# Graph network layer: edge messages, sums per node, update and normalisation

A Trainium2 kernel in raw Bass, and a series of changes to it. Each change is traced through the code, then its result is given.

The 212500 edges are cut into 208 pairs of eight 128-edge tiles (the last pair holds 532 edges), and the buffers of a pair rotate through four slots. For each pair, Pool gathers source rows into `gath` (the first six pairs gather raw features instead), the scalar engine copies a window of destination rows into `rhs`, and the vector engine builds one-hot matrices. The tensor engine runs `pre`, `summing` and `window` in a skewed schedule and raises `pe_steps` once per step. The vector engine adds the gathered rows in `add_gathered` and each pair's sums to a ring in `add_sums`; finished chunks of nodes then pass through the update and normalisation stages. Counting semaphores such as `pe_steps`, `hsum_made`, `rhs_made` and `added` order the engines, and a general path serves inputs that do not fit the windows.

## The inputs

The reference program's inputs, by name, type and shape:

~~~text
x: float32 [12500, 64]
src: int32 [212500]
dst: int32 [212500]
edge_attr_32: float32 [212500, 32]
L0_gnn_mW1: float32 [160, 128]
L0_gnn_mb1: float32 [128]
L0_gnn_mW2: float32 [128, 64]
L0_gnn_mb2: float32 [64]
L0_gnn_uW1: float32 [128, 128]
L0_gnn_ub1: float32 [128]
L0_gnn_uW2: float32 [128, 64]
L0_gnn_ub2: float32 [64]
~~~

## The kernel

This version passes the check below. Parts that the changes do not touch are left out, as marked.

~~~python
from contextlib import ExitStack
from itertools import count as count_up
import concourse.bass as bass
from concourse import mybir
F32 = mybir.dt.float32
I32 = mybir.dt.int32
U8 = mybir.dt.uint8
ALU = mybir.AluOpType
ACT = mybir.ActivationFunctionType
AX_X = mybir.AxisListType.X
P = 128
N, E = 12500, 212500
D, DE, H = 64, 32, 128
EPS = 1e-5
TILES = 4
GE = TILES * P
PT = 2 * TILES
PW = PT * P
NG = -(-E // GE)
PAIRS = -(-E // PW)
SLOTS = 4
ITERS = PAIRS // SLOTS
LAST_PAIR = PAIRS - 1
LAST_COUNT = E - LAST_PAIR * PW
TAIL = LAST_COUNT - GE
ET = -(-E // P)
WIN = P - DE
WMAX = N - WIN
NC = 256
NP = NC // 2
CHUNKS = N // NC
LAST = (N - CHUNKS * NC) // 2
LAG = 6
ENDS = CHUNKS + 1 - (ITERS - LAG)
TURN = 8
RING = TURN * NC
DEG = 96
BLOCKS = CHUNKS + 1
PLACE_MAX = N - 1 + CHUNKS * NC
XZ = (BLOCKS - 1) * 2 * NC + 2 * NC + N - CHUNKS * NC
HIGH = (1 << 14) - NC
NEAR_END = PAIRS - 3
XC = PT * P
XN = N // XC
XLAST = (N - XN * XC) // 4
XL = 2
TABLE = [(q, P if q < XN else XLAST) for q in range(XN + 1)]
RAW = 6
FIRST = RAW + 1
PREP = 3
TWOS = 10
DFIRST = 6 * SLOTS
SI, SR = LAST_PAIR // 3, 3
ZEROS_ACT = (1, 3)
ZEROS_DVE = (0, 2, 4, 5, 6)
Q_FITS = 7
Q_WEIGHTS = 8
Q_DST = 4
Q_PAIRS = 8
X_AFTER = {0: 3, 1: 4, 3: 5, 5: 6}
ONES = 100
UPD, Y, SQUARES, SCALE, STORE, PUT = 0, 1, 2, 3, 4, 5
STAGES = ((UPD,), (Y,), (SQUARES,), (SCALE, PUT))
EARLY = 16
COL_FROM = 11
COL_EVERY = 2
COL_TILE = PT - 1
COL_ACT = 60
COL_LOADS = (12, 16, 12, 12, 8)
COL_DVE = 32
COL_GROUP = 6
DVE_FROM = COL_ACT
assert sum(COL_LOADS) == COL_ACT and all(n % 4 == 0 for n in COL_LOADS)
WORD = 4
COL_MADE = 6
BASE = 16512 + NC * WORD
TAB = (PAIRS + 2) // 2
LAST_ROWS = TILES - 1
LAST_TILES = ((LAST_ROWS, P), (TILES, TAIL))
GR = H + 1
SUM_ROWS = -(-(N + P) // P) * P
# ... lines 82 to 87 left out
def gnn_kernel(nc, x, xT, srcT, dst, dstT, edgeT, mW1, mb1, mW2T, mb2, uW1, ub1, uW2, ub2, out):
    table_src = nc.dram_tensor("table_src", (N, H), F32, kind="Internal").ap()
    table_dst = nc.dram_tensor("table_dst", (N, H), F32, kind="Internal").ap()
    sums_d = nc.dram_tensor("sums_d", (SUM_ROWS, GR), F32, kind="Internal").ap()
    with ExitStack() as ctx:
        def sb(name, shape, dt=F32):
            return ctx.enter_context(nc.sbuf_tensor(name, shape, dt))
        def pb(name, shape):
            return ctx.enter_context(nc.psum_tensor(name, shape, F32))
        def sem(name):
            return ctx.enter_context(nc.semaphore(name))
# ... lines 99 to 106 left out
        ring_i = both_i[DE:DE + 1, :]
        idx_all = sb("idx_all", [P, PAIRS * PT], I32)
        raw_x = sb("raw_x", [P, RAW - SLOTS, PT, D])
        gath = sb("gath", [P, SLOTS, PW])
        onehot = sb("onehot", [P, SLOTS, PT * WIN])
        lhs = sb("lhs", [P, SLOTS, PW])
        rhs = sb("rhs", [P, SLOTS, H])
        xwin = sb("xwin", [D + 1, SLOTS, WIN])
        hid = sb("hid", [P, SLOTS, PW])
        deg = sb("deg", [P, SLOTS])
        place = sb("place", [P, PAIRS])
        lane = sb("lane", [P, 1])
        col_f = sb("col_f", [P, 2 * TAB])
        col_tab = sb("col_tab", [P, 2, P], I32)
        col_x = sb("col_x", [D, SLOTS, P])
        root = sb("root", [P, 1])
        ident = sb("ident", [P, P])
        iota = sb("iota", [P, WIN])
        ones = sb("ones", [P, P])
# ... lines 126 to 268 left out
        block = ctx.enter_context(nc.Block())
        def after(eng, s, value):
            if not isinstance(value, int) or value > 0:
                eng.wait_ge(s, value)
        def let(eng):
            eng.sem_inc(passed, 1)
        def cols(start, count):
            return slice(start, start + count) if isinstance(start, int) else bass.ds(start, count)
        def spot(n):
            return n + n // NC * NC + NC
        def chunk(c, count):
            return cols(c * 2 * NC + NC, count)
        def sums_of(c, count):
            return cols(c * 2 * NC, count)
        def pair(it, k, back=0):
            it, k = it + (k - back) // SLOTS, (k - back) % SLOTS
            p = it * SLOTS + k
            return None if isinstance(p, int) and not 0 <= p < PAIRS else (p, it, k)
        def is_last(p):
            return isinstance(p, int) and p == LAST_PAIR
        def hot(k, j, m):
            return onehot[0:m, k, j * WIN:(j + 1) * WIN]
        def win(p, k):
            at = 2 * P + (p // 2 * P if isinstance(p, int) and p < PREP else 0)
            return ps_sum[(k + 1) % 2][0:WIN, at:at + P]
        def parts(p):
            return ((0, TILES, P), (TILES, 1, TAIL)) if is_last(p) else ((0, PT, P),)
        def tiles_of(p):
            return [(first + j, m) for first, t, m in parts(p) for j in range(t)]
        def rows_of(p):
            return LAST_ROWS if is_last(p) else PT
        def count_of(p):
            return LAST_COUNT if is_last(p) else PW
        def steps_for_pre(p):
            return 0 if isinstance(p, int) and p < 0 else p + 2 if is_raw(p) else p
        def steps_for_sum(p):
            return 0 if isinstance(p, int) and p < 0 else p + 3
        def steps_for_window(p):
            return p - 2
# ... lines 308 to 314 left out
            def end(i, stage):
                c = ITERS - LAG + i
                node(c, stage, NP if c < CHUNKS else LAST, i)
# ... lines 318 to 340 left out
        def is_raw(p):
            return isinstance(p, int) and p < RAW
        def raw(r, j):
            return hid[:, r, j * D:(j + 1) * D] if r < SLOTS else raw_x[:, r - SLOTS, j, :]
        def has_cols(p):
            return COL_FROM <= p < PAIRS and (p - COL_FROM) % COL_EVERY == 0
        def col_tile(p):
            return LAST_ROWS if is_last(p) else COL_TILE
        def gathers_of(p):
            return rows_of(p) if is_last(p) else PT - has_cols(p)
        def got(p):
            return 16 * sum(gathers_of(q) for q in range(RAW, p + 1) if q % SLOTS == p % SLOTS)
        def col_batches(p):
            return sum(has_cols(q) for q in range(COL_FROM, p + 1))
        def col_before(p):
            return next((q for q in range(p - SLOTS, COL_FROM - 1, -SLOTS) if has_cols(q)), None)
        def first_cols(p):
            return has_cols(p) and col_before(p) is None
        def zeroed_before(p):
            return sum(first_cols(q) for q in range(p + 1))
        def two_of(p):
            return 16 * len([q for q in range(TWOS, p + 1, 2) if q // 2 % 2 == p // 2 % 2])
        def edges_here(eng, p, it, k):
            eng.wait_ge(edge_in[k], it * 16 + 16) if p < TWOS else eng.wait_ge(edge_two_in[k // 2], two_of(p))
        def dst_here(eng, p, it, k):
            eng.wait_ge(dst_b_in[k], it * 16 + 16) if p < TWOS else eng.wait_ge(dst_two_in[k // 2], two_of(p))
        col_regs = count_up()
        def load_regs(eng, p, start, count):
            row, half = p % TAB, p // TAB
            regs = [eng.alloc_register(f"col{next(col_regs)}") for n in range(count)]
            for n in range(0, count, 32):
                eng.load(regs[n:n + 32], col_tab[row:row + 1, half, start + n:start + min(n + 32, count)])
            return regs
        def column(eng, reg):
            at = eng.snap(reg, donate=True, min_val=BASE, max_val=BASE + PLACE_MAX * WORD, out_of_modulus=WORD)
            return xz[0:D, NC:XZ].bitcast(U8)[:, bass.ds(at - BASE, WORD)].bitcast(F32)
        def copy_batch(eng, copy, k, start, regs):
            for n in range(0, len(regs), COL_GROUP):
                of = [column(eng, reg) for reg in regs[n:n + COL_GROUP]]
                for col in of:
                    eng.lower_ap(col)
                for j, col in enumerate(of):
                    ins = copy(col_x[:, k, start + n + j:start + n + j + 1], col)
            return ins
        def two_columns(eng, first, second):
            def wide(reg, start):
                low = BASE - (NC - start) * WORD
                at = eng.snap(reg, donate=True, min_val=low, max_val=low + PLACE_MAX * WORD, out_of_modulus=WORD)
                return xz[0:D, start:XZ].bitcast(U8)[:, bass.ds(at - low, (NC + 1) * WORD)].bitcast(I32)[:, ::NC]
            return wide(first, NC), wide(second, 0)
# ... lines 391 to 394 left out
                    for col in two:
                        nc.vector.lower_ap(col)
                for j, (first, second) in enumerate(of):
                    at = start + n + 2 * j
                    ins = nc.vector.tensor_tensor(to[:, at:at + 2].bitcast(I32), first, second, ALU.bitwise_or)
            return ins
        def wait_cols(eng, p):
            if p == COL_FROM:
                eng.wait_ge(cols_tabled, 6)
            if col_before(p) is not None:
                eng.wait_ge(pe_steps, steps_for_pre(col_before(p)))
            let(eng)
        def src_by_tile(p, j, m):
            return bass.IndirectOffsetOnAxis(ap=idx_all[0:m, p * PT + j:p * PT + j + 1], axis=0)
        HALVES = (slice(0, DFIRST * PT), slice(DFIRST * PT, NG * TILES))
        def free(c, slot):
            return c - slot if isinstance(c, int) else c
        def all_nodes(eng, node, looped=True):
            for c in range(1 if looped else CHUNKS):
                for k in range(UPD, STORE + 1):
                    node(c, k, NP)
# ... lines 416 to 419 left out
            for k in range(UPD, STORE + 1):
                node(CHUNKS, k, LAST)
        def tiles(eng, tile):
            tile(0, P)
            with eng.Fori(1, ET - 1) as t:
                tile(t, P)
            tile(ET - 1, E - (ET - 1) * P)
        def blocks(eng, part):
            part(0, P)
            with eng.Fori(1, N // P) as b:
                part(b, P)
            part(N // P, N % P)
        def stored(eng, phase):
            for k in range(SLOTS):
                eng.wait_ge(rows_stored[phase][k], 16 * sum(q % SLOTS == k for q, _ in TABLE))
        def blocks_of(i):
            return slice(i * XL * XC // NC, min((i + 1) * XL * XC // NC, BLOCKS))
# ... lines 437 to 454 left out
        def _(sp):
            def load_dst(half):
                at = HALVES[half]
                sp.dma_start(dst_i[:, at], dstT[:, at]).then_inc(dst_in[half], 16)
            def load_pair(p, it, k):
                count = count_of(p)
                after(sp, pe_steps, steps_for_pre(p - SLOTS))
                sp.dma_start(lhs[WIN:P, k, 0:count], edgeT[:, cols(p * PW, count)]).then_inc(edge_in[k], 16)
                here = dst[cols(p * PW, count)].rearrange("(a n) -> a n", a=1)
                sp.dma_start(dst_t[0:WIN, k, 0:count], here.broadcast_to([WIN, count])).then_inc(dst_b_in[k], 16)
            def load_two(p, it, k):
                count = count_of(p) + count_of(p + 1)
                sp.wait_ge(pe_steps, steps_for_pre(p + 1 - SLOTS))
                to = lhs[WIN:P, k:k + 2, :].rearrange("p s n -> p (s n)")[:, 0:count]
                sp.dma_start(to, edgeT[:, cols(p * PW, count)]).then_inc(edge_two_in[k // 2], 16)
                here = dst[cols(p * PW, count)].rearrange("(a n) -> a n", a=1)
                to = dst_t[0:WIN, k:k + 2, :].rearrange("p s n -> p (s n)")[:, 0:count]
                sp.dma_start(to, here.broadcast_to([WIN, count])).then_inc(dst_two_in[k // 2], 16)
            win_regs = []
            def load_window(p, it, k):
# ... lines 475 to 517 left out
            def step(it, k):
                if isinstance(it, int) and (it, k) == (0, 1):
                    load_dst(1)
                if (it, k) == (0, 2):
                    sp.dma_start(idx_all[:, EARLY * PT:], srcT[:, EARLY * PT:PAIRS * PT]).then_inc(idx_last_in, 16)
                if pair(it, k, -SLOTS):
                    load_window(*pair(it, k, -SLOTS))
                later = pair(it, k, -PREP)
                if later and later[0] < TWOS:
                    load_pair(*later)
                elif later and later[0] % 2 == 0:
                    load_two(*later)
# ... lines 530 to 534 left out
            with sp.Else():
                for p in range(PREP):
                    sp.wait_ge(edge_in[p], 16)
                    sp.wait_ge(dst_b_in[p], 16)
                    sp.wait_ge(win_in[p], 16)
                sp.wait_ge(win_in[PREP], 16)
                sp.wait_ge(idx_rest_in, 16)
                sp.wait_ge(onehot_made, 2)
                sp.wait_ge(lhs_made, 2)
                sp.dma_start(mb1b, mb1.broadcast_to([P, H])).then_inc(mb1_in, 16)
                sp.wait_ge(g_zero, 1)
                sp.dma_start(sums_d.rearrange("(r p) g -> p r g", p=P),
                             g_new.rearrange("p (a g) -> p a g", a=1).broadcast_to([P, SUM_ROWS // P, GR])).then_inc(g_cleared, 16)
                def load(t, m):
                    if isinstance(t, int) and t == 0:
                        sp.wait_ge(idx_first_in, 16)
                        for r in range(RAW):
                            sp.wait_ge(raw_got[r], 16 * PT)
                    after(sp, g_put, t * 16)
                    let(sp)
# ... lines 555 to 559 left out
                def back(b, m):
                    after(sp, g_turn, b)
                    sp.dma_start(g_old[0:m, :], sums_d[cols(b * P, m), :]).then_inc(g_back, 16)
# ... lines 563 to 565 left out
        def _(pool):
            def then(n, ins):
                ins.then_inc(consts, 1)
                pool.wait_ge(consts, n)
# ... lines 570 to 578 left out
            then(7, nc.gpsimd.memset(eps[:, :], EPS))
            then(8, nc.gpsimd.memset(xwin[D:D + 1, :, :], 1.0))
            then(9, nc.gpsimd.iota(lane[:, :], [[0, 1]], base=0, channel_multiplier=1,
                                   allow_small_or_imprecise_dtypes=True))
            then(10, nc.gpsimd.iota(upper[:, :], [[NC // SLOTS, PAIRS]], base=NC * (TURN - LAG) - WIN - NC * (SLOTS - 1) // SLOTS,
                                   channel_multiplier=0, allow_small_or_imprecise_dtypes=True))
            then(11, nc.gpsimd.memset(bound[:, NEAR_END:PAIRS], float(NC * CHUNKS)))
            pool.wait_ge(idx_first_in, 16)
            for r in range(RAW):
                for j in range(PT):
                    pool.indirect_dma_start(raw(r, j), None, x, src_by_tile(r, j, P)).then_inc(raw_got[r], 16)
            pool.wait_ge(fits_ready, 1)
            fit = pool.value_load(fits[0:1, 0:1], min_val=0, max_val=1)
            stored(pool, 0)
            def step(it, k):
                p, it, k = pair(it, k)
                if is_raw(p):
                    return
                if p >= RAW + SLOTS:
                    pool.wait_ge(hsum_made, p - SLOTS + 1)
                if p == EARLY:
                    pool.wait_ge(idx_last_in, 16)
                let(pool)
                for n, (j, m) in enumerate(tiles_of(p)[0:gathers_of(p)]):
                    if n == 1 and p > RAW:
                        pool.wait_ge(gathered[(k - 1) % SLOTS], got(p - 1))
                        let(pool)
                    pool.indirect_dma_start(gath[0:m, k, j * H:(j + 1) * H], None, table_src, src_by_tile(p, j, m)).then_inc(gathered[k], 16)
            with pool.If(fit == 1):
                pool.wait_ge(idx_rest_in, 16)
                pairs(pool, step, lambda *chunk: None, lambda i: None)
            with pool.Else():
                stored(pool, 1)
                pool.wait_ge(lhs_made, 2)
                for p in range(PREP):
                    pool.wait_ge(edge_in[p], 16)
# ... lines 615 to 622 left out
                def tile(t, m):
# ... lines 624 to 632 left out
                    let(pool)
                    pool.indirect_dma_start(sums_d, bass.IndirectOffsetOnAxis(ap=g_iout[0:m, :], axis=0),
                                            g_new[0:m, :], None).then_inc(g_put, 16)
                tiles(pool, tile)
        @block.tensor
        def _(pe):
            pe.wait_ge(weights_in, 16)
            def window(p, it, k):
                pe.wait_ge(win_in[k], it * 16 + 16)
                pe.wait_ge(edge_w_in, 16)
                if not (isinstance(p, int) and p < PREP):
                    pe.wait_ge(rhs_made, p - 1)
                return nc.tensor.matmul(win(p, k), xwin[:, k, :], w_dst[:, :], start=True, stop=True)
            def turn_raw(p):
                pe.wait_ge(raw_got[p], 16 * PT)
                after(pe, hid_made, p - 1)
                for j in range(PT):
                    mm = nc.tensor.transpose(ps_pre[p % 2][0:D, j * P:(j + 1) * P], raw(p, j), ident[:, :])
                mm.then_inc(raw_turned, 1)
            zeroed = {i: (xdeg_zero_act, n + 1) for n, i in enumerate(ZEROS_ACT)}
            zeroed |= {i: (xdeg_zero_dve, n + 2) for n, i in enumerate(ZEROS_DVE)}
            def make_rows(phase, q, m):
                kk, w = ((P, w_src), (D, w_dst))[phase]
                pe.wait_ge(x_in[q // XL], 16)
                pe.wait_ge(*zeroed[q // XL])
                after(pe, rows_out[phase], q - 1)
                for j in range(PT if m == P else 4):
# ... lines 660 to 663 left out
            for q, m in TABLE:
# ... lines 665 to 674 left out
                if q == Q_WEIGHTS:
                    pe.wait_ge(node_w_in, 16 * 7)
                    nc.tensor.matmul(ps_node[:, 0:H], mw2t[:, :], uw1b[:, :], start=True, stop=True)
                    nc.tensor.matmul(ps_node[0:DEG + 1, H:2 * H], mb2c[:, :], uw1b[:, :], start=True, stop=True).then_inc(node_w, 1)
            pe.wait_ge(fits_ready, 1)
            fit = pe.value_load(fits[0:1, 0:1], min_val=0, max_val=1)
            def pre(p, it, k):
                to = ps_pre[k % 2]
                pe.wait_ge(lhs_made, p + 1)
                edges_here(pe, p, it, k)
                pe.wait_ge(rhs_made, p + 1)
                if is_raw(p):
                    pe.wait_ge(raw_copied, p + 1)
                    pe.wait_ge(raw_zero, 1)
                    for j in range(PT):
                        nc.tensor.matmul(to[:, j * H:(j + 1) * H], lhs[:, k, j * P:(j + 1) * P], rhs[:, k, :], start=True, stop=False)
                        mm = nc.tensor.matmul(to[:, j * H:(j + 1) * H], raw_t[:, j * P:(j + 1) * P], w_src[:, :], start=False, stop=True)
                    mm.then_inc(raw_pre, 1)
                    return
                pe.wait_ge(hsum_made, p - 1)
                for j, m in tiles_of(p):
                    by_cols = has_cols(p) and (j == col_tile(p) or j == TILES and is_last(p))
# ... lines 697 to 705 left out
            def summing(p, it, k):
                bank = ps_sum[k % 2]
                pe.wait_ge(hid_made, p + 1)
                if is_last(p):
                    pe.wait_ge(last_made, len(LAST_TILES))
                pe.wait_ge(onehot_made, p + 1)
                after(pe, added, 2 * (p - 1))
                pe.wait_ge(rhs_made, min(p + SLOTS, PAIRS) if isinstance(p, int) else p + SLOTS)
                for j, m in tiles_of(p):
                    nc.tensor.matmul(bank[:, 0:WIN], hid[0:m, k, j * H:(j + 1) * H], hot(k, j, m),
                                     start=(j == 0), stop=(m == TAIL or j == PT - 1))
                return nc.tensor.matmul(bank[:, P:P + WIN], deg[0:WIN, k:k + 1].broadcast_to([WIN, P]), ident[0:WIN, 0:WIN],
                                        start=True, stop=True)
            def step(it, k):
                before = pair(it, k, 1)
                if it * SLOTS + k == COL_MADE + 1:
                    pe.wait_ge(cols_listed, 2)
                    for half in range(2):
                        ins = nc.tensor.transpose(ps_node[0:TAB, half * P:(half + 1) * P], col_f[:, half * TAB:(half + 1) * TAB], ident[:, :])
                    ins.then_inc(cols_turned, 1)
                if before and is_raw(before[0]) and before[0] > 0:
                    turn_raw(before[0])
                if pair(it, k, 2):
                    done = summing(*pair(it, k, 2))
                if before and is_raw(before[0]):
                    pre(*before)
                if pair(it, k, -1) and not is_raw(pair(it, k, -1)[0]):
                    done = pre(*pair(it, k, -1))
                if pair(it, k, -PREP):
                    done = window(*pair(it, k, -PREP))
                done.then_inc(pe_steps, 1)
            def tail(i):
                if i in (0, 2):
                    summing(*pair(ITERS, 0, 2 - i // 2)).then_inc(pe_steps, 1)
            def node(c, k, m, i=0, general=False):
                bank = ps_ends[i]
                if k == UPD:
                    if general:
                        pe.wait_ge(g_copied, 2 * (N // P + 1))
                    else:
                        done = {CHUNKS - 1: NEAR_END, CHUNKS: PAIRS}[c] if isinstance(c, int) and c >= CHUNKS - 1 else (c + (LAG - 1)) * SLOTS
                        pe.wait_ge(added, 2 * done)
                        if i:
                            pe.wait_ge(hsum_made, PAIRS - 1)
                    after(pe, yout_made, free(c, i))
                    if isinstance(c, int) or not general:
# ... lines 752 to 760 left out
                    nc.tensor.matmul(bank[:, 0:2 * m], w_x[DEG:DEG + 1, :], degs, start=False, stop=False)
                    nc.tensor.matmul(bank[:, 0:2 * m], w_x[0:D, :], xz[0:D, at], start=False, stop=True).then_inc(upd_pre, 1)
                if k == Y:
                    if c == 0:
# ... lines 765 to 773 left out
            with pe.If(fit == 1):
                pe.wait_ge(rows_out[0], len(TABLE))
                turn_raw(0)
                pe.wait_ge(w_dst_in, 32)
# ... lines 778 to 781 left out
            with pe.Else():
                pe.wait_ge(rows_out[0], len(TABLE))
                pe.wait_ge(w_dst_in, 32)
                for q, m in TABLE:
                    make_rows(1, q, m)
                def tile(t, m):
                    pe.wait_ge(g_e_in, t * 16 + 16)
                    pe.wait_ge(g_col, t + 1)
                    nc.tensor.matmul(ps_pre[0][0:m, 0:H], g_e[:, 0:m], g_w, start=True, stop=True)
                    nc.tensor.transpose(ps_turn[0][0:m, 0:m], g_col_b[0:m, 0:m], ident[0:m, 0:m]).then_inc(g_mm, 1)
                    pe.wait_ge(g_ready, t + 1)
                    nc.tensor.matmul(ps_sum[0][0:m, 0:GR], g_same[0:m, 0:m], g_h[0:m, :], start=True, stop=True).then_inc(g_comb, 1)
                tiles(pe, tile)
                def part(b, m):
                    pe.wait_ge(g_back, b * 16 + 16)
                    after(pe, g_copied, 2 * b)
                    nc.tensor.transpose(ps_turn[0][:, 0:m], g_old[0:m, 0:H], ident[0:m, 0:m])
                    nc.tensor.transpose(ps_turn[1][0:DEG + 1, 0:m], g_old[0:m, GR - DEG - 1:GR], ident[0:m, 0:m]).then_inc(g_turn, 1)
                blocks(pe, part)
                all_nodes(pe, lambda c, k, m: node(c, k, m, 0, True), looped=False)
        @block.scalar
        def _(act):
# ... lines 804 to 806 left out
            def zeros(i):
                to = xz_by[D:P, blocks_of(i), NC:2 * NC]
                of = ones[D:P, 0:1].rearrange("p (a b) -> p a b", a=1).broadcast_to([P - D, to.shape[1], NC])
                nc.scalar.activation(to, of, ACT.Copy, scale=0.0).then_inc(xdeg_zero_act, 1)
# ... lines 811 to 819 left out
            def copy_raw(p):
                act.wait_ge(raw_turned, p + 1)
                after(act, raw_pre, p)
                nc.scalar.copy(raw_t[0:D, :], ps_pre[p % 2][0:D, :]).then_inc(raw_copied, 1)
            def copy_window(p, it, k):
                act.wait_ge(first_wins, 1) if isinstance(p, int) and p < PREP else act.wait_ge(pe_steps, steps_for_window(p))
                after(act, added, 2 * (p - SLOTS))
                nc.scalar.copy(rhs[0:WIN, k, :], win(p, k)).then_inc(rhs_made, 1)
            def copy_rows(q, m):
                act.wait_ge(rows_made, q + 1)
                after(act, rows_stored[0][q % SLOTS], q // SLOTS * 16)
                width = XC if m == P else 4 * H
                nc.scalar.copy(rows[0][0:m, q % SLOTS, 0:width], ps_pre[q % 2][0:m, 0:width]).then_inc(rows_out[0], 1)
# ... lines 833 to 843 left out
            def first_regs(p):
                wait_cols(act, p)
                act_regs.append(load_regs(act, p, 0, COL_LOADS[0]))
            def relu_raw(p):
                after(act, pe_steps, steps_for_sum(p - SLOTS))
                act.wait_ge(raw_pre, p + 1)
                nc.scalar.activation(hid[:, p % SLOTS, :], ps_pre[p % 2][:, :], ACT.Relu).then_inc(hid_made, 1)
                act.wait_ge(hid_made, p + 1)
                act.sem_inc(hsum_made, 1)
            def relu(p, it, k):
                act.wait_ge(hsum_made, p + 1)
                h = hid[:, k, 0:rows_of(p) * H]
                nc.scalar.activation(h, h, ACT.Relu).then_inc(hid_made, 1)
            def relu_last(p, it, k):
                act.wait_ge(pe_steps, steps_for_pre(p))
                for j, m in LAST_TILES:
                    at = slice(j * H, (j + 1) * H)
                    nc.scalar.activation(hid[0:m, k, at], ps_pre[k % 2][0:m, at], ACT.Relu).then_inc(last_made, 1)
            def step(it, k):
                before = pair(it, k, 1)
                if before and is_raw(before[0]):
                    if before[0] > 0:
                        copy_raw(before[0])
                    relu_raw(before[0])
                elif before:
                    relu(*before)
                p = it * SLOTS + k
                to = (k + 2) % SLOTS
                if has_cols(p + 2):
                    if p + 2 == COL_FROM:
                        first_regs(p + 2)
                    held = act_regs.pop() + load_regs(act, p + 2, COL_LOADS[0], COL_LOADS[1])
                    copy_batch(act, nc.scalar.copy, to, 0, held)
                    start = len(held)
                    for count in COL_LOADS[2:]:
                        done = copy_batch(act, nc.scalar.copy, to, start, load_regs(act, p + 2, start, count))
                        start += count
                    done.then_inc(cols_act, 1)
                if p + 2 >= COL_FROM and has_cols(p + 3):
                    first_regs(p + 3)
                if p + 2 == LAST_PAIR:
                    act.wait_ge(pe_steps, steps_for_pre(PAIRS - SLOTS))
                    let(act)
                    held = load_regs(act, PAIRS, 0, TAIL)
                    copy_batch(act, nc.scalar.copy, PAIRS % SLOTS, 0, held).then_inc(cols_act, 1)
                if pair(it, k, 1 - PREP) and pair(it, k, 1 - PREP)[0] >= PREP:
                    copy_window(*pair(it, k, 1 - PREP))
            def tail(i):
                if i == 0:
                    relu_last(*pair(ITERS, 0, 1))
                if i == 1:
                    relu(*pair(ITERS, 0, 1))
            def node(c, k, m, i=0):
                if k == UPD:
                    act.wait_ge(upd_pre, c + 1)
                    after(act, y_pre, free(c, i))
                    nc.scalar.activation(upd[:, i, 0:2 * m], ps_ends[i][:, 0:2 * m], ACT.Relu, bias=ub1c[:, 0:1]).then_inc(upd_made, 1)
                if k == SQUARES:
                    act.wait_ge(y_pre, c + 1)
                    after(act, yout_made, free(c, i))
                    for j in range(2):
                        nc.scalar.activation(sq[0:m, i, j, :], ps_ends[i][0:m, 2 * P + j * D:2 * P + (j + 1) * D], ACT.Square,
                                             accum_out=stat[0:m, i, 2, j:j + 1]).then_inc(var_made, 1)
                    act.wait_ge(var_made, 2 * c + 2)
                    nc.scalar.activation(stat[0:m, i, 3, :], stat[0:m, i, 2, :], ACT.Sqrt, bias=eps[0:m, 0:1],
# ... lines 909 to 921 left out
                def part(b, m):
                    act.wait_ge(g_turn, b + 1)
                    at = b * P + b // (NC // P) * NC
                    nc.scalar.copy(xz[:, cols(at, m)], ps_turn[0][:, 0:m]).then_inc(g_copied, 1)
                    nc.scalar.copy(xz[DEG:DEG + 1, cols(at + NC, m)], ps_turn[1][DEG:DEG + 1, 0:m]).then_inc(g_copied, 1)
# ... lines 927 to 930 left out
        def _(dve):
            steps = [0]
            def link(ins):
                steps[0] += 1
                ins.then_inc(chain, 1)
                dve.wait_ge(chain, steps[0])
            def zeros(i):
                nc.vector.memset(xz_by[D:P, blocks_of(i), NC:2 * NC], 0.0).then_inc(xdeg_zero_dve, 1)
# ... lines 939 to 952 left out
            for lo, hi, ba in sets:
                link(nc.vector.tensor_scalar(lo, lo, float(WMAX), None, ALU.min))
                link(nc.vector.tensor_tensor(hi, hi, lo, ALU.subtract))
                link(nc.vector.tensor_scalar(hi, hi, float(WIN - 1), 0.0, ALU.subtract, ALU.max))
                nc.vector.tensor_reduce(ba, hi, AX_X, ALU.add).then_inc(bad_made, 1)
            low_by_row = low[:, :].rearrange("p (a r) -> p a r", a=1).broadcast_to([SI, SI, SR])
            diagonal = ident[0:SI, 0:SI].rearrange("p (i a) -> p i a", a=1).broadcast_to([SI, SI, SR])
# ... lines 960 to 967 left out
            link(nc.vector.tensor_tensor(latest[:, :], latest[:, :], ps_sum[0][0:1, PAIRS:PAIRS + 1], ALU.add))
            nc.vector.tensor_scalar(fits[:, :], latest[:, :], 0.0, None, ALU.is_equal).then_inc(fits_ready, 1)
            nc.vector.tensor_copy(start_i[:, :], ps_sum[0][0:1, 0:PAIRS])
            link(nc.vector.tensor_copy(start_b[:, :], ps_sum[0][:, 0:PAIRS]))
            link(nc.vector.tensor_copy(ps_iota[:, WIN:WIN + PAIRS], start_b[:, :]))
            def relative(half):
# ... lines 974 to 980 left out
                starts = ps_iota[:, WIN + groups_of.start:WIN + groups_of.stop].rearrange("p (s a) -> p s a", a=1)
                nc.vector.tensor_tensor(by_group, by_group, starts.broadcast_to([P, count, PT]), ALU.subtract).then_inc(dst_made, 1)
                dve.wait_ge(dst_made, 2 * half + 2)
            relative(0)
# ... lines 985 to 987 left out
            def onehots(p, it, k):
                after(dve, pe_steps, steps_for_sum(p - SLOTS))
                for first, t, m in parts(p):
                    to = onehot[0:m, k, first * WIN:(first + t) * WIN].rearrange("p (t w) -> p t w", t=t)
                    at = dst_rel[0:m, cols(p * PT + first, t)].rearrange("p (t a) -> p t a", a=1)
                    nums = ps_iota[0:m, 0:WIN].rearrange("p (a w) -> p a w", a=1)
                    ins = nc.vector.tensor_tensor(to, nums.broadcast_to([m, t, WIN]), at.broadcast_to([m, t, WIN]), ALU.is_equal)
                ins.then_inc(onehot_made, 1)
            def turned(p, it, k):
                count = count_of(p)
                dst_here(dve, p, it, k)
                after(dve, pe_steps, steps_for_sum(p - SLOTS))
                whole = lhs[0:WIN, k, 0:count]
                nc.vector.tensor_scalar(whole, whole.bitcast(I32), place[0:WIN, cols(p, 1)], 0.0, ALU.is_equal,
                                        ALU.add, accum_out=deg[0:WIN, k:k + 1]).then_inc(lhs_made, 1)
            for p in range(2):
                turned(p, 0, p)
                onehots(p, 0, p)
            nc.vector.memset(xz_by[:, 0:5, 0:NC], 0.0).then_inc(cleared, 1)
            nc.vector.memset(xz_by[0:D, 5:BLOCKS, 0:NC], 0.0).then_inc(cleared, 1)
            nc.vector.memset(xz[0:D, BLOCKS * 2 * NC:XZ], 0.0).then_inc(cleared, 1)
            for i in range(1, -(-N // RING)):
                ins = (nc.vector.tensor_scalar(turns, start_b[DE:DE + 1, :], float(RING), None, ALU.is_ge) if i == 1 else
                       nc.vector.scalar_tensor_tensor(out=turns, in0=start_b[DE:DE + 1, :], scalar=float(i * RING), in1=turns, op0=ALU.is_ge, op1=ALU.add))
                link(ins)
            nc.vector.scalar_tensor_tensor(out=ring_i[:, :], in0=turns, scalar=float(-RING), in1=start_b[DE:DE + 1, :], op0=ALU.mult,
                                           op1=ALU.add).then_inc(rings_made, 1)
            dve.wait_ge(fits_ready, 1)
            fit = dve.value_load(fits[0:1, 0:1], min_val=0, max_val=1)
            def add_gathered(p, it, k):
                if isinstance(p, int) and p == RAW:
                    dve.wait_ge(hsum_made, RAW)
                dve.wait_ge(pe_steps, steps_for_pre(p))
                dve.wait_ge(gathered[k], got(p))
                if first_cols(p):
                    dve.wait_ge(gath_zero, zeroed_before(p))
                if is_last(p):
                    dve.wait_ge(last_made, len(LAST_TILES))
                at = slice(0, rows_of(p) * H)
                nc.vector.tensor_tensor(hid[:, k, at], ps_pre[k % 2][:, at], gath[:, k, at], ALU.add).then_inc(hsum_made, 1)
                if first_cols(p + SLOTS):
                    dve.wait_ge(hsum_made, p + 1)
                    nc.vector.memset(gath[:, k, COL_TILE * H:PW], 0.0).then_inc(gath_zero, 1)
            starts = {}
            def load_starts(p):
                regs = [dve.alloc_register(f"start{p + i}") for i in range(SLOTS)]
                dve.load(regs, ring_i[0:1, p:p + SLOTS])
                starts.update((p + i, reg) for i, reg in enumerate(regs))
            def place_sums(p):
                at = bass.ds(dve.snap(starts.pop(p), donate=True, min_val=0, max_val=RING - 1), WIN)
                dve.lower_ap(agg[:, at])
                dve.lower_ap(deg_sum[:, at])
                return at
            def add_sums(p, it, k, at=None):
                if at is None:
                    at = place_sums(p)
                dve.wait_ge(pe_steps, steps_for_sum(p))
                after(dve, added, 2 * p)
                after(dve, ring_zero, zeroed[0])
                nc.vector.tensor_tensor(agg[:, at], agg[:, at], ps_sum[k % 2][:, 0:WIN], ALU.add).then_inc(added, 1)
                nc.vector.tensor_tensor(deg_sum[:, at], deg_sum[:, at], ps_sum[k % 2][DEG:DEG + 1, P:P + WIN], ALU.add).then_inc(added, 1)
            zeroed = [0]
            def clear(at):
                for sums in (agg, deg_sum):
                    nc.vector.memset(sums[:, at], 0.0).then_inc(ring_zero, 1)
                    zeroed[0] += 1
            def step(it, k):
                if isinstance(it, int) and (it, k) == (1, 0):
                    relative(1)
                before = pair(it, k, 1)
                if before and not is_raw(before[0]):
                    add_gathered(*before)
                if not (isinstance(it, int) and pair(it, k)[0] < 2):
                    onehots(*pair(it, k))
                p = it * SLOTS + k
                if p % SLOTS == SLOTS - 1:
                    load_starts(p - SLOTS + 1)
                at = place_sums(p - 3) if p >= 3 else None
                if p == COL_MADE:
                    dve.wait_ge(idx_last_in, 16)
                    for at_f, at_i in ((slice(0, LAST_PAIR), slice(COL_TILE, LAST_PAIR * PT, PT)),
                                       (slice(LAST_PAIR, 2 * TAB), slice(LAST_PAIR * PT + LAST_ROWS, LAST_PAIR * PT + LAST_ROWS + 2 * TAB - LAST_PAIR))):
                        nc.vector.tensor_copy(col_f[:, at_f], idx_all[:, at_i]).then_inc(cols_listed, 1)
                if p == COL_MADE + 2:
                    dve.wait_ge(cols_turned, 1)
                    table = col_tab[0:TAB, :, :]
                    parts_of = tuple((col_tab[0:TAB, :, at], float(low)) for at, low in (
                        (slice(0, DVE_FROM), BASE), (slice(DVE_FROM, P, 2), BASE), (slice(DVE_FROM + 1, P, 2), BASE - NC * WORD)))
                    nc.vector.tensor_copy(table, ps_node[0:TAB, 0:2 * P].rearrange("p (h n) -> p h n", n=P)).then_inc(cols_tabled, 1)
                    dve.wait_ge(cols_tabled, 1)
                    nc.vector.tensor_scalar(high_i[0:TAB, :, :], table, HIGH, 2, ALU.bitwise_and, ALU.logical_shift_left).then_inc(cols_tabled, 1)
                    dve.wait_ge(cols_tabled, 2)
                    nc.vector.scalar_tensor_tensor(out=table, in0=table, scalar=float(WORD), in1=high_i[0:TAB, :, :], op0=ALU.mult,
                                                   op1=ALU.add).then_inc(cols_tabled, 1)
                    dve.wait_ge(cols_tabled, 3)
                    for to, low in parts_of:
                        nc.vector.tensor_scalar(to, to, low, None, ALU.add).then_inc(cols_tabled, 1)
                if has_cols(p + 1):
                    to, start = (k + 1) % SLOTS, DVE_FROM + COL_DVE
                    done = join_batch(col_x[:, to, :], start, load_regs(dve, p + 1, start, P - start))
                    done.then_inc(cols_dve, 1)
                if has_cols(p + 2):
                    wait_cols(dve, p + 2)
                after_this = pair(it, k, -1)
                if after_this and after_this[0] >= 2:
                    turned(*after_this)
                if pair(it, k, 3):
                    add_sums(*pair(it, k, 3), at)
                if has_cols(p + 2):
                    to = (k + 2) % SLOTS
                    held = load_regs(dve, p + 2, DVE_FROM, COL_DVE)
                    join_batch(col_x[:, to, :], DVE_FROM, held).then_inc(cols_dve, 1)
            def tail(i):
                if i == 0:
                    add_gathered(*pair(ITERS, 0, 1))
                if i == 1:
                    add_sums(*pair(ITERS, 0, 3))
                if i == 2:
                    add_sums(*pair(ITERS, 0, 2))
                if i == 3:
                    add_sums(*pair(ITERS, 0, 1))
            def node(c, k, m, i=0, general=False):
                whole = [m, 2, D]
                if k == SCALE:
# ... lines 1112 to 1116 left out
                    yc = ps_ends[i][0:m, 2 * P:2 * P + 2 * D].rearrange("p (j f) -> p j f", j=2)
                    nc.vector.tensor_tensor(yout[0:m, i, :, :], yc, inv.broadcast_to(whole), ALU.mult).then_inc(yout_made, 1)
                    if not general and c + TURN <= CHUNKS:
                        clear(cols(c * NC % RING, NC))
# ... lines 1121 to 1152 left out
                    def then(ins, n):
                        ins.then_inc(g_step, 1)
                        dve.wait_ge(g_step, t * 10 + n)
# ... lines 1156 to 1175 left out
def kernel(**inputs):
# ... lines 1177 to 1181 left out
    def by_tile(a):
        return _np.pad(a, (0, NG * GE - E)).reshape(NG * TILES, P).T
# ... lines 1184 to 1192 left out
    for name, a in zip(names, laid):
        a = _np.ascontiguousarray(a)
        arrays[f"in_{name}_dram"] = a
        args.append(nc.dram_tensor(f"in_{name}_dram", a.shape, _mybir.dt.from_np(a.dtype), kind="ExternalInput").ap())
    args.append(nc.dram_tensor("out_0_dram", (N, D), F32, kind="ExternalOutput").ap())
# ... lines 1198 to 1201 left out
~~~

## The check

Each version is built for the chip and then run in the instruction-level simulator with its race detector on. The run must end, and the outputs must be finite and agree with the reference within bounds. A version can fail by a data race (a PSUM bank conflict among them), a semaphore race, a deadlock, NaN or inf, wrong values, a read of memory that it has not written, or a refusal by the build. The simulator fills memory that was never written with NaN and refuses most reads of bytes that still belong to an earlier tile.

## Change 1, to the kernel above

~~~diff
--- before.py
+++ after.py
@@ -598,11 +598,10 @@
                     pool.wait_ge(hsum_made, p - SLOTS + 1)
                 if p == EARLY:
                     pool.wait_ge(idx_last_in, 16)
+                if p > RAW:
+                    pool.wait_ge(gathered[(k - 1) % SLOTS], got(p - 1))
                 let(pool)
-                for n, (j, m) in enumerate(tiles_of(p)[0:gathers_of(p)]):
-                    if n == 1 and p > RAW:
-                        pool.wait_ge(gathered[(k - 1) % SLOTS], got(p - 1))
-                        let(pool)
+                for j, m in tiles_of(p)[0:gathers_of(p)]:
                     pool.indirect_dma_start(gath[0:m, k, j * H:(j + 1) * H], None, table_src, src_by_tile(p, j, m)).then_inc(gathered[k], 16)
             with pool.If(fit == 1):
                 pool.wait_ge(idx_rest_in, 16)
~~~

In `pool`'s `step`, the change moves the wait on `gathered[(k - 1) % SLOTS]` from before a pair's second gather to before its first, and drops the second `let(pool)`. Two things are to be checked: whether `gathered[(k - 1) % SLOTS]` can reach `got(p - 1)` from gathers already issued, and whether slot `k` of `gath` has been read by `add_gathered` before the first gather overwrites it.

`gathered[k]` is raised by 16 for each gather of the pairs in slot `k`. `got(p - 1)` sums `gathers_of(q)` over pair `p - 1` and the earlier pairs of its slot: for `p` = 7 it is 8 * 16 = 128 on `gathered[2]`, for `p` = 12 it is (8 + 7) * 16 = 240 on `gathered[3]`. Pool issued all of these in earlier calls of `step`, and the next gather on that semaphore belongs to pair `p + 3`. The target is the full count of what has been issued, so the wait can be met, and only by all of it. The Trainium skill's page DMA: Bandwidth & Descriptors states that only a full count shows landed data. No printed line waits on `passed`.

Slot `k` was last read by `add_gathered(p - 4)`, which lifts `hsum_made` to `p - 3`. `pool.wait_ge(hsum_made, p - SLOTS + 1)` asks for that value from `p` = 10 on and still stands above the loop. Pairs 6 to 9 are the first in their slots and have no earlier `add_gathered`.

Verdict: it passes the check.

Result: the version passed the check.

## Change 2, on top of change 1

~~~diff
--- before.py
+++ after.py
@@ -594,14 +594,14 @@
                 p, it, k = pair(it, k)
                 if is_raw(p):
                     return
-                if p >= RAW + SLOTS:
-                    pool.wait_ge(hsum_made, p - SLOTS + 1)
-                if p == EARLY:
-                    pool.wait_ge(idx_last_in, 16)
                 if p > RAW:
                     pool.wait_ge(gathered[(k - 1) % SLOTS], got(p - 1))
-                let(pool)
-                for j, m in tiles_of(p)[0:gathers_of(p)]:
+                tiles = tiles_of(p)[0:gathers_of(p)]
+                for n, (j, m) in enumerate(tiles):
+                    if n == 1 and p + 1 == EARLY:
+                        pool.wait_ge(idx_last_in, 16)
+                    if n == len(tiles) - 1 and RAW + SLOTS <= p + 1 < PAIRS:
+                        pool.wait_ge(hsum_made, p + 1 - SLOTS + 1)
                     pool.indirect_dma_start(gath[0:m, k, j * H:(j + 1) * H], None, table_src, src_by_tile(p, j, m)).then_inc(gathered[k], 16)
             with pool.If(fit == 1):
                 pool.wait_ge(idx_rest_in, 16)
@@ -681,8 +681,8 @@
                 to = ps_pre[k % 2]
                 pe.wait_ge(lhs_made, p + 1)
                 edges_here(pe, p, it, k)
-                pe.wait_ge(rhs_made, p + 1)
                 if is_raw(p):
+                    pe.wait_ge(rhs_made, p + 1)
                     pe.wait_ge(raw_copied, p + 1)
                     pe.wait_ge(raw_zero, 1)
                     for j in range(PT):
~~~

The change moves `pool`'s waits on `hsum_made` and `idx_last_in` into the preceding pair's gather loop, drops `let(pool)`, and makes `pre` wait on `rhs_made` only for raw pairs. Two things are to be checked: whether `rhs[:, k, :]` is complete before `pre` reads it for every other pair, and whether each gather follows the release of its `gath` slot and the arrival of its `idx_all` columns.

In its step s the tensor engine runs `summing(s - 2)` before `pre(s + 1)`. For `p` >= 6, `pre(p)` therefore stands in step `p - 1`, behind `summing(p - 3)`. The wait in `summing` is for `min(p + SLOTS, PAIRS)` of its own pair, here min(p + 1, 208), which is `p + 1` because `p` is at most 207. That is the value the removed line asked for, on the same engine: for pair 6, `summing(3)` waits for 7 in step 5. Raw pairs keep their own wait.

Pair `p` may overwrite its `gath` slot once `add_gathered(p - 4)` has lifted `hsum_made` to `p - 3`. The loop of pair `p - 1` now waits for exactly that before its last gather: `hsum_made` >= 7 stands before the eighth gather of pair 9, ahead of pair 10. The range test covers pairs 10 to 207. `add_gathered(p - 4)` needs gathers that Pool issued earlier, so no circle forms. `idx_last_in` is awaited before the second gather of pair 15, and its columns, from `EARLY * PT` = 128, are first used on Pool by pair 16.

Verdict: it passes the check.

Result: the version passed the check.

## Change 3, on top of change 2

~~~diff
--- before.py
+++ after.py
@@ -401,9 +401,6 @@
         def wait_cols(eng, p):
             if p == COL_FROM:
                 eng.wait_ge(cols_tabled, 6)
-            if col_before(p) is not None:
-                eng.wait_ge(pe_steps, steps_for_pre(col_before(p)))
-            let(eng)
         def src_by_tile(p, j, m):
             return bass.IndirectOffsetOnAxis(ap=idx_all[0:m, p * PT + j:p * PT + j + 1], axis=0)
         HALVES = (slice(0, DFIRST * PT), slice(DFIRST * PT, NG * TILES))
@@ -585,6 +582,8 @@
             then(11, nc.gpsimd.memset(bound[:, NEAR_END:PAIRS], float(NC * CHUNKS)))
             pool.wait_ge(idx_first_in, 16)
             for r in range(RAW):
+                if r > 0:
+                    pool.wait_ge(raw_got[r - 1], 16 * PT)
                 for j in range(PT):
                     pool.indirect_dma_start(raw(r, j), None, x, src_by_tile(r, j, P)).then_inc(raw_got[r], 16)
             pool.wait_ge(fits_ready, 1)
@@ -638,8 +637,9 @@
             pe.wait_ge(weights_in, 16)
             def window(p, it, k):
                 pe.wait_ge(win_in[k], it * 16 + 16)
-                pe.wait_ge(edge_w_in, 16)
-                if not (isinstance(p, int) and p < PREP):
+                if isinstance(p, int) and p < PREP:
+                    pe.wait_ge(edge_w_in, 16)
+                elif p < PREP + 2:
                     pe.wait_ge(rhs_made, p - 1)
                 return nc.tensor.matmul(win(p, k), xwin[:, k, :], w_dst[:, :], start=True, stop=True)
             def turn_raw(p):
@@ -681,8 +681,8 @@
                 to = ps_pre[k % 2]
                 pe.wait_ge(lhs_made, p + 1)
                 edges_here(pe, p, it, k)
+                pe.wait_ge(rhs_made, p + 1)
                 if is_raw(p):
-                    pe.wait_ge(rhs_made, p + 1)
                     pe.wait_ge(raw_copied, p + 1)
                     pe.wait_ge(raw_zero, 1)
                     for j in range(PT):
@@ -1040,12 +1040,16 @@
             def add_sums(p, it, k, at=None):
                 if at is None:
                     at = place_sums(p)
-                dve.wait_ge(pe_steps, steps_for_sum(p))
+                if p >= PAIRS - SLOTS:
+                    dve.wait_ge(pe_steps, steps_for_sum(p))
                 after(dve, added, 2 * p)
-                after(dve, ring_zero, zeroed[0])
+                if zeroed[0] > awaited[0]:
+                    dve.wait_ge(ring_zero, zeroed[0])
+                    awaited[0] = zeroed[0]
                 nc.vector.tensor_tensor(agg[:, at], agg[:, at], ps_sum[k % 2][:, 0:WIN], ALU.add).then_inc(added, 1)
                 nc.vector.tensor_tensor(deg_sum[:, at], deg_sum[:, at], ps_sum[k % 2][DEG:DEG + 1, P:P + WIN], ALU.add).then_inc(added, 1)
             zeroed = [0]
+            awaited = [0]
             def clear(at):
                 for sums in (agg, deg_sum):
                     nc.vector.memset(sums[:, at], 0.0).then_inc(ring_zero, 1)
~~~

The change thins waits in `wait_cols`, `window` and `add_sums`, chains the raw gathers pair by pair, and makes `pre` wait on `rhs_made` for all pairs. Two things are to be checked: whether an earlier wait on `pe_steps` orders `summing` before `add_sums` for every `p` below `PAIRS - SLOTS`, and whether `pre` has finished with a `col_x` slot before either engine rewrites it.

`summing(p)` stands in tensor step `p + 2` and is complete at `pe_steps` = `p + 3`, since matmuls complete in program order (the Trainium skill, TensorE: Matmul & The Clock Gate). `add_sums(p)` stands in vector step `p + 3`, after `turned(p + 4)`, whose line `after(dve, pe_steps, steps_for_sum(p - SLOTS))` waits for the same `p + 3`. Pair `p + 4` exists up to 207, so this reaches `p` = 203. `PAIRS - SLOTS` is 204, and from there `add_sums` waits for itself.

A column pair `p` reuses the `col_x` slot of pair `p - 4`, whose `pre` ends at `pe_steps` = `p - 4`. The scalar engine fills the slot in its step `p - 2`; its step `p - 3` ended with `copy_window(p - 1)`, which waits for `pe_steps` >= `p - 3`. The vector engine writes in steps `p - 2` and `p - 1`, and `add_gathered(p - 3)`, at the head of the first, waits for `p - 3` too. For pair 15 both have waited for 12 against the 11 that pair 11 needs. The tail columns in slot 0 keep their own wait. From pair 5 on, `window(p)` stands behind `summing(p - 5)`, which waits for `rhs_made` >= `p - 1`, and a skipped `ring_zero` wait was already made for the same count.

Verdict: it passes the check.

Result: the version passed the check.

## Change 4, to the kernel above

~~~diff
--- before.py
+++ after.py
@@ -401,9 +401,6 @@
         def wait_cols(eng, p):
             if p == COL_FROM:
                 eng.wait_ge(cols_tabled, 6)
-            if col_before(p) is not None:
-                eng.wait_ge(pe_steps, steps_for_pre(col_before(p)))
-            let(eng)
         def src_by_tile(p, j, m):
             return bass.IndirectOffsetOnAxis(ap=idx_all[0:m, p * PT + j:p * PT + j + 1], axis=0)
         HALVES = (slice(0, DFIRST * PT), slice(DFIRST * PT, NG * TILES))
~~~

The change removes from `wait_cols` the wait on `pe_steps` for the slot's previous column pair, and the `let(eng)` after it. Two things are to be checked: whether other waits on the scalar and vector engines order their `col_x` writes after the `pre` that read that slot, and whether `load_regs` still reads `col_tab` only after `cols_tabled` reaches 6.

Odd pairs from 11 on take columns, so pair `p` reuses the `col_x` slot of `p - 4`. `pre(p - 4)` runs in tensor step `p - 5` and is counted at `pe_steps` = `p - 4`. The scalar engine copies columns of pair `p` in its step `p - 2`. The step before ended with `copy_window(p - 1)`, which waits for `steps_for_window(p - 1)` = `p - 3`. The vector engine joins columns 60 to 91 in step `p - 2` and 92 to 127 in step `p - 1`; the former opens with `add_gathered(p - 3)`, which waits for `pe_steps` >= `p - 3`. For pair 15 each engine has waited for 12, and pair 11 needs 11.

`cols_tabled` rises by one for the copy, the mask and the multiply, and by three in the loop over `parts_of`: 6 in all. The line `eng.wait_ge(cols_tabled, 6)` stays. The scalar engine meets it through `first_regs(11)` in step 9, before its first `load_regs`; the vector engine meets it in step 9 before its own. No later printed line writes `col_tab`, so one wait per engine serves all pairs.

Verdict: it passes the check.

Result: the version passed the check.

## Change 5, on top of change 2

~~~diff
--- before.py
+++ after.py
@@ -63,7 +63,7 @@
 STAGES = ((UPD,), (Y,), (SQUARES,), (SCALE, PUT))
 EARLY = 16
 COL_FROM = 11
-COL_EVERY = 2
+COL_EVERY = LAST_PAIR - 11
 COL_TILE = PT - 1
 COL_ACT = 60
 COL_LOADS = (12, 16, 12, 12, 8)
@@ -681,8 +681,8 @@
                 to = ps_pre[k % 2]
                 pe.wait_ge(lhs_made, p + 1)
                 edges_here(pe, p, it, k)
+                pe.wait_ge(rhs_made, p + 1)
                 if is_raw(p):
-                    pe.wait_ge(rhs_made, p + 1)
                     pe.wait_ge(raw_copied, p + 1)
                     pe.wait_ge(raw_zero, 1)
                     for j in range(PT):
~~~

The change sets `COL_EVERY` to `LAST_PAIR - 11`, so only pairs 11 and `LAST_PAIR` take columns, and makes `pre` wait on `rhs_made` for all pairs. Two things are to be checked: whether the counts from `got`, `col_batches` and `zeroed_before` match the increments made, and whether the last tile of `gath` holds zeros or gathered rows, as each pair requires, when `add_gathered` reads it.

`COL_EVERY` becomes 196, so `has_cols` accepts only 11 and 207. `gathers_of` gives 7 for pair 11, 3 for pair 207 and 8 otherwise. Pool slices its loop with it and `got` sums it: `got(11)` is 16 * (8 + 7) = 240, `got(15)` is 16 * 23 = 368. `col_batches` gives 1 at pair 11 and 2 at 207, and the column batches run under the same test. `col_before(207)` steps down by 4 and finds 11, since 196 = 49 * 4, so only pair 11 is `first_cols`. One memset raises `gath_zero`, and `zeroed_before(11)` is 1.

That memset, in `add_gathered(7)`, clears the eighth tile of slot 3 after that pair's sum is made. Pair 11 gathers tiles 0 to 6, so its `add_gathered` reads zeros there, behind the `gath_zero` wait. Pair 15 gathers all eight tiles, after Pool has waited for `hsum_made` >= 12, which follows that read. Pair 13 now gathers eight tiles, and slot 1 is never cleared. Pair 207 reads only `rows_of(p) * H` = 384 columns, exactly its three gathered tiles.

Verdict: it passes the check.

Result: the version passed the check.

## Change 6, to the kernel above

~~~diff
--- before.py
+++ after.py
@@ -585,6 +585,8 @@
             then(11, nc.gpsimd.memset(bound[:, NEAR_END:PAIRS], float(NC * CHUNKS)))
             pool.wait_ge(idx_first_in, 16)
             for r in range(RAW):
+                if r > 0:
+                    pool.wait_ge(raw_got[r - 1], 16 * PT)
                 for j in range(PT):
                     pool.indirect_dma_start(raw(r, j), None, x, src_by_tile(r, j, P)).then_inc(raw_got[r], 16)
             pool.wait_ge(fits_ready, 1)
@@ -1041,12 +1043,16 @@
             def add_sums(p, it, k, at=None):
                 if at is None:
                     at = place_sums(p)
-                dve.wait_ge(pe_steps, steps_for_sum(p))
+                if p >= PAIRS - SLOTS:
+                    dve.wait_ge(pe_steps, steps_for_sum(p))
                 after(dve, added, 2 * p)
-                after(dve, ring_zero, zeroed[0])
+                if zeroed[0] > awaited[0]:
+                    dve.wait_ge(ring_zero, zeroed[0])
+                    awaited[0] = zeroed[0]
                 nc.vector.tensor_tensor(agg[:, at], agg[:, at], ps_sum[k % 2][:, 0:WIN], ALU.add).then_inc(added, 1)
                 nc.vector.tensor_tensor(deg_sum[:, at], deg_sum[:, at], ps_sum[k % 2][DEG:DEG + 1, P:P + WIN], ALU.add).then_inc(added, 1)
             zeroed = [0]
+            awaited = [0]
             def clear(at):
                 for sums in (agg, deg_sum):
                     nc.vector.memset(sums[:, at], 0.0).then_inc(ring_zero, 1)
~~~

The change makes each raw pair's gathers wait for the previous pair's, limits `add_sums`' `pe_steps` wait to the last `SLOTS` pairs, and waits on `ring_zero` only when its target has grown. Two things are to be checked: whether another vector-engine wait orders `summing(p)` before `add_sums` reads `ps_sum` for earlier pairs, and whether every `clear` is complete before sums are added to that range.

In vector step s the order is `onehots(s)`, `turned(s + 1)`, `add_sums(s - 3)`. `summing(s - 3)` is counted when `pe_steps` reaches s, by `steps_for_sum`. `turned(s + 1)` waits for `steps_for_sum(s + 1 - SLOTS)`, which is s as well. From s = 3, where `turned(4)` waits for 3, to s = 206, where `turned(207)` waits for 206, this covers `add_sums` for pairs 0 to 203. In step 207 there is no pair 208, but pair 204 equals `PAIRS - SLOTS`, so its own wait for 207 is kept, as are those of pairs 205 to 207.

Each `clear` issues two memsets, each raising `ring_zero` by 1, and adds 2 to `zeroed[0]` as it is issued in the vector engine's stream. `add_sums` skips its wait only when `zeroed[0]` equals `awaited[0]`: no memset has been issued since the last wait, and that wait asked for this very count. `ring_zero` only rises, so the earlier wait still proves every clear complete.

The raw gathers wait for 8 * 16 = 128 on `raw_got[r - 1]`, all issued already.

Verdict: it passes the check.

Result: the version passed the check.

## Change 7, on top of change 6

~~~diff
--- before.py
+++ after.py
@@ -585,8 +585,6 @@
             then(11, nc.gpsimd.memset(bound[:, NEAR_END:PAIRS], float(NC * CHUNKS)))
             pool.wait_ge(idx_first_in, 16)
             for r in range(RAW):
-                if r > 0:
-                    pool.wait_ge(raw_got[r - 1], 16 * PT)
                 for j in range(PT):
                     pool.indirect_dma_start(raw(r, j), None, x, src_by_tile(r, j, P)).then_inc(raw_got[r], 16)
             pool.wait_ge(fits_ready, 1)
@@ -1043,8 +1041,7 @@
             def add_sums(p, it, k, at=None):
                 if at is None:
                     at = place_sums(p)
-                if p >= PAIRS - SLOTS:
-                    dve.wait_ge(pe_steps, steps_for_sum(p))
+                dve.wait_ge(pe_steps, steps_for_sum(p))
                 after(dve, added, 2 * p)
                 if zeroed[0] > awaited[0]:
                     dve.wait_ge(ring_zero, zeroed[0])
~~~

The change removes the wait on `raw_got[r - 1]` between raw pairs' gathers and restores `add_sums`' `pe_steps` wait for every pair, keeping the `awaited` test on `ring_zero`. Two things are to be checked: whether `awaited[0]` skips a wait only when an earlier one on the vector engine covered the same clears, and whether every reader of the raw buffers waits for its own pair's `raw_got`.

`zeroed[0]` grows by one for each memset in `clear`, and each such memset raises `ring_zero` by one. `awaited[0]` is set only beside `dve.wait_ge(ring_zero, zeroed[0])`, to the number waited for. Both belong to the vector engine's stream. When the test is false the two are equal, so an earlier wait on the same engine already asked for all memsets issued so far; at the start both are 0 and nothing has been cleared. The restored `pe_steps` wait asks for `p + 3`, which `turned(p + 4)` has already asked for up to pair 203, so it adds no circle.

There are six semaphores `raw_got[r]`, each raised by 16 for each of the eight gathers of one pair. `turn_raw(p)`, the reader, waits for `16 * PT` = 128 on its own `raw_got[p]` before its eight transposes, and 128 is the full count. `raw(r, j)` names a separate 64-column block for each pair and tile, so 48 gathers in flight do not overlap. `relu_raw(p)` reuses `hid` only after `raw_pre` >= `p + 1`, behind the transposes. The general path waits for all six.

Verdict: it passes the check.

Result: the version passed the check.
